# A change to a kernel

A Trainium2 kernel in Tile for eight cores. Each change is traced through the code before it is run; then its result is given, and at the end why.

## The inputs

From the reference program:

~~~python
kernel_name = 'mk_prb_d1_jaxref_r4_f2e13b'
~~~

The reference program's inputs, by name, type and shape, before any split over the cores:

~~~text
L0_attn_x: bfloat16 [16, 512, 256]
L0_attn_w_qkv: bfloat16 [768, 256]
L0_attn_w_out: bfloat16 [256, 256]
L0_ffn_wqkv: bfloat16 [2, 256, 1536]
L0_ffn_q_scale: bfloat16 [2, 64]
L0_ffn_k_scale: bfloat16 [2, 64]
L0_ffn_wo: bfloat16 [2, 512, 256]
L0_ffn_ln_g: bfloat16 [2, 256]
L0_ffn_ln_b: bfloat16 [2, 256]
L0_ffn_w1: bfloat16 [2, 256, 1364]
L0_ffn_b1: bfloat16 [2, 1364]
L0_ffn_w2: bfloat16 [2, 682, 256]
L0_ffn_b2: bfloat16 [2, 256]
~~~

## The kernel

This version passes the check below.

~~~python
import numpy as np
import ml_dtypes
import concourse.bass as bass
import concourse.tile as tile
from concourse import mybir
BF = mybir.dt.bfloat16
F32 = mybir.dt.float32
AF = mybir.ActivationFunctionType
OP = mybir.AluOpType
AX = mybir.AxisListType
CORES = ("core_a", "core_b", "hbm")
NS = 2
L = 512
NT = 4
HID = 682
SHIFT = 30.0
MASKED = -3.0e38
def input_shard_spec():
    return {"L0_attn_x": (CORES, None, None)}
def _bf(a):
    return np.ascontiguousarray(np.asarray(a, dtype=np.float32).astype(ml_dtypes.bfloat16))
def _consts():
    c = {}
    c["ident"] = _bf(np.eye(128))
    d = np.zeros((128, 128), np.float32)
    for b in range(4):
        for i in range(32):
            for j in range(32):
                if i % 16 == j % 16:
                    d[32 * b + i, 32 * b + j] = 1.0
    c["dup"] = _bf(d)
    e0 = np.zeros((128, 128), np.float32)
    e0[0, :] = 1.0
    c["row0"] = _bf(e0)
    c["cmask"] = _bf(np.tile(np.where(np.arange(128)[:, None] > np.arange(128)[None, :], -1e30, 0.0), (1, 2)))
    half = 8
    inv = 1.0 / 10000.0 ** (np.arange(half) / half)
    ang = np.arange(L)[:, None] * inv[None, :]
    cs = np.concatenate([np.cos(ang), np.cos(ang)], -1).T
    sn = np.concatenate([np.sin(ang), np.sin(ang)], -1).T
    blk = np.concatenate([cs, sn], 0)
    c["rope_a"] = _bf(np.tile(blk, (4, 1)))
    hi = np.arange(0, 64, 2, dtype=np.float64)
    inv = 1.0 / 10000.0 ** (hi / 64)
    t = np.arange(L, dtype=np.float64)
    fr = t[:, None] * inv[None, :]
    fr = np.concatenate([fr, fr], -1)
    base = (hi + 0.4 * 64) / (1.4 * 64)
    power = (t - L // 2) / 64.0
    sc = base[None, :] ** power[:, None]
    sc = np.concatenate([sc, sc], -1)
    sgn = np.concatenate([-np.ones(32), np.ones(32)])[None, :]
    tab = np.stack([np.stack([np.cos(fr) * sc, np.cos(fr) / sc], 1),
                    np.stack([sgn * np.sin(fr) * sc, sgn * np.sin(fr) / sc], 1)], 1)
    tab = tab.reshape(NT, 128, 2, 2, 64).transpose(1, 0, 2, 3, 4)
    c["xpos"] = np.ascontiguousarray(tab.astype(np.float32).reshape(128, NT * 256))
    return c
class Kern:
    def __init__(self, tc, ins, outs):
        self.tc, self.nc, self.ins, self.out = tc, tc.nc, ins, outs[0]
    def load(self, pool):
        nc, ins = self.nc, self.ins
        C = _consts()
        Q = [nc.sync, nc.scalar]
        def ext(name, shape, view, dt=BF, q=0, dst=None):
            t = pool.tile(shape, dt, name=name)
            Q[q].dma_start(out=t[:] if dst is None else dst(t), in_=view)
            return t
        def const(name, shape, dt, q):
            return ext(name, shape, nc.inline_tensor(C[name], name="c_" + name)[:, :], dt, q)
        self.x0 = pool.tile([128, NS, NT, 256], BF, name="x0")
        xv = ins["L0_attn_x"][:, :, :].rearrange("s (t p) c -> p s t c", p=128)
        self.lw = [{}, {}]
        def wqkv(l, q):
            self.lw[l]["wqkv"] = ext(f"wqkv{l}", [128, 2, 1536], ins["L0_ffn_wqkv"][l].rearrange("(c p) e -> p c e", p=128), q=q)
        def sc(l, q):
            t = pool.tile([128, 2, 64], BF, name=f"sc{l}")
            for i, n in enumerate(["L0_ffn_q_scale", "L0_ffn_k_scale"]):
                Q[q].dma_start(out=t[:, i, :], in_=ins[n][l:l + 1, :].partition_broadcast(128))
            self.lw[l]["sc"] = t
        def rest(l, q):
            w = self.lw[l]
            w["wo"] = ext(f"wo{l}", [128, 4, 256], ins["L0_ffn_wo"][l].rearrange("(c p) e -> p c e", p=128), q=q)
            r = pool.tile([18, 128], BF, name=f"vrow{l}")
            nc.vector.memset(r[:], 0.0)
            b1 = ins["L0_ffn_b1"]
            for a in range(2):
                o = a * HID
                Q[q].dma_start(out=r[a * 6:a * 6 + 5, :], in_=b1[l, o:o + 640].rearrange("(c p) -> c p", p=128))
                Q[q].dma_start(out=r[a * 6 + 5:a * 6 + 6, :42], in_=b1[l:l + 1, o + 640:o + 682])
            for i, n in enumerate(["L0_ffn_ln_g", "L0_ffn_ln_b", "L0_ffn_b2"]):
                Q[q].dma_start(out=r[12 + 2 * i:14 + 2 * i, :], in_=ins[n][l, :].rearrange("(c p) -> c p", p=128))
            w["vrow"] = r
            w["w1"] = pool.tile([128, 2, 2, HID], BF, name=f"w1{l}")
            for kc in range(2):
                Q[q].dma_start(out=w["w1"][:, kc],
                               in_=ins["L0_ffn_w1"][l][kc * 128:(kc + 1) * 128, :].rearrange("p (a e) -> p a e", a=2))
            w["w2"] = pool.tile([128, 6, 256], BF, name=f"w2{l}")
            Q[q].dma_start(out=w["w2"][:, 0:5, :], in_=ins["L0_ffn_w2"][l][0:640, :].rearrange("(c p) e -> p c e", p=128))
            Q[q].dma_start(out=w["w2"][:42, 5, :], in_=ins["L0_ffn_w2"][l][640:682, :])
        self.bias = {}
        for n, v in (("eps", 1e-5), ("rs", 0.5 * 30 * float(np.log(2.0))), ("sh", -SHIFT)):
            t = pool.tile([128, 1], F32, name="bias_" + n)
            nc.vector.memset(t[:], v)
            self.bias[n] = t
        nc.sync.dma_start(out=self.x0[:, 0], in_=xv[:, 0])
        self.ident = const("ident", [128, 128], BF, 1)
        self.wqkvn = ext("wqkvn", [128, 6, 256], ins["L0_attn_w_qkv"][:, :].rearrange("(c p) d -> p c d", p=128), q=1)
        nc.sync.dma_start(out=self.x0[:, 1], in_=xv[:, 1])
        wq = pool.tile([128, 2, 1536], BF, name="wqkv0")
        wv = ins["L0_ffn_wqkv"][0].rearrange("(c p) e -> p c e", p=128)
        nc.sync.dma_start(out=wq[:, :, 0:1024], in_=wv[:, :, 0:1024])
        self.lw[0]["wqkv"] = wq
        self.rope_a = const("rope_a", [128, L], BF, 1)
        self.dup = const("dup", [128, 128], BF, 1)
        sc(0, 0)
        self.xpos = const("xpos", [128, NT * 256], F32, 0)
        nc.sync.dma_start(out=wq[:, :, 1024:1536], in_=wv[:, :, 1024:1536])
        self.cmask = const("cmask", [128, 256], BF, 0)
        rest(0, 0)
        sc(1, 0)
        wqkv(1, 0)
        self.woutn = ext("woutn", [128, 2, 256], ins["L0_attn_w_out"][:, :].rearrange("(c p) d -> p c d", p=128))
        self.row0 = const("row0", [128, 128], BF, 0)
        rest(1, 0)
        self.b2row = pool.tile([128, 256], BF, name="b2row")
        nc.gpsimd.memset(self.b2row[:], 0.0)
        nc.sync.dma_start(out=self.b2row[0:1, :], in_=ins["L0_ffn_b2"][1:2, :])
        self.rall = pool.tile([128, 2, 128], F32, name="rall")
        self.ones = pool.tile([128, 1], BF, name="ones")
        nc.gpsimd.memset(self.ones[:], 1.0)
        self.tab = [pool.tile([128, NT, 2, 2, 64], BF, name=f"tab{l}") for l in range(2)]
        self.wqk_a = pool.tile([128, 2, 32, 32], BF, name="wqk_a")
        self.wv_a = pool.tile([128, 2, 256], BF, name="wv_a")
        self.wout_a = pool.tile([128, 2, 256], BF, name="wout_a")
    def prep_attn(self, sm):
        nc = self.nc
        for dc in range(2):
            pt = sm.tile([128, 6, 128], BF, name="sm")
            for ec in range(6):
                nc.tensor.transpose(pt[:, ec, :], self.wqkvn[:, ec, dc * 128:(dc + 1) * 128], self.ident[:])
            qk = pt[:, 0:4, :].rearrange("p c (h d) -> p (c h) d", d=16)
            nc.scalar.copy(self.wqk_a[:, dc, :, 0:16], qk)
            nc.vector.tensor_scalar_mul(self.wqk_a[:, dc, :, 16:24], qk[:, :, 8:16], -1.0)
            nc.vector.tensor_copy(self.wqk_a[:, dc, :, 24:32], qk[:, :, 0:8])
            nc.scalar.copy(self.wv_a[:, dc, :], pt[:, 4:6, :].rearrange("p c e -> p (c e)"))
    def prep_out(self, sm):
        nc = self.nc
        pt = sm.tile([128, 2, 2, 128], BF, name="sm")
        for dc in range(2):
            for ec in range(2):
                nc.tensor.transpose(pt[:, dc, ec, :], self.woutn[:, ec, dc * 128:(dc + 1) * 128], self.ident[:])
        nc.vector.tensor_copy(self.wout_a[:], pt[:].rearrange("p a b c -> p a (b c)"))
    def prep_tab(self, l):
        nc, w, t = self.nc, self.lw[l], self.tab[l]
        xp = self.xpos[:].rearrange("p (t a b d) -> p t a b d", t=NT, a=2, b=2)
        for a in range(2):
            nc.gpsimd.tensor_tensor(t[:, :, 0, a, :], xp[:, :, 0, a, :],
                                    w["sc"][:, a:a + 1, :].to_broadcast([128, NT, 64]), OP.mult)
            for hf in range(2):
                nc.gpsimd.tensor_tensor(t[:, :, 1, a, hf * 32:hf * 32 + 32], xp[:, :, 1, a, hf * 32:hf * 32 + 32],
                                        w["sc"][:, a:a + 1, 32 - hf * 32:64 - hf * 32].to_broadcast([128, NT, 32]), OP.mult)
    def prep_vec(self, l, pool, sm):
        nc, w = self.nc, self.lw[l]
        pt = sm.tile([128, 18], BF, name="sm")
        nc.tensor.transpose(pt[:], w["vrow"][:], self.ident[:18, :18])
        w["vecf"] = pool.tile([128, 18], F32, name=f"vecf{l}")
        nc.vector.tensor_copy(w["vecf"][:], pt[:])
    def rstd(self, pool, var, n):
        nc = self.nc
        ln = pool.tile([128, n], F32, name="ln_" + str(n))
        r = pool.tile([128, n], F32, name="rstd_" + str(n))
        nc.scalar.activation(ln[:], var, AF.Ln, bias=self.bias["eps"][:])
        nc.scalar.activation(r[:], ln[:], AF.Exp, scale=-0.5)
        return r
    def body(self, safe, pers, work, big, sm, store):
        nc, tc = self.nc, self.tc
        xT = [[pers.tile([128, 2, 1 + L], BF, name=f"xT{l}{s}") for s in range(NS)] for l in range(2)]
        oT = [pers.tile([128, 4, 1 + L], BF, name=f"oT{s}") for s in range(NS)]
        v65 = [pers.tile([128, NT, 8, 65], BF, name=f"v65_{s}") for s in range(NS)]
        v17 = [pers.tile([128, NT, 16, 17], BF, name=f"v17_{s}") for s in range(NS)]
        aoT = [pers.tile([128, 2, L], BF, name=f"aoT{s}") for s in range(NS)]
        on_a = [pers.tile([128, NT, 256], BF, name=f"ona{s}") for s in range(NS)]
        for s in range(NS):
            for l in range(2):
                nc.gpsimd.memset(xT[l][s][:, :, 0:1], 0.0)
            nc.gpsimd.memset(oT[s][:, :, 0:1], 0.0)
            nc.gpsimd.memset(v65[s][:, :, :, 64:65], 1.0)
            nc.gpsimd.memset(v17[s][:, :, :, 16:17], 1.0)
        mv0 = {}
        def ln0_stats(s):
            mv = mv0[s] = work.tile([128, NT, 2], F32, name="mv0")
            for t in range(NT):
                st = work.tile([128, 6], F32, name="bst0")
                nc.vector.bn_stats(st[:], self.x0[:, s, t, :])
                nc.vector.bn_aggr(mv[:, t, :], st[:])
        def ln0(s):
            mv = mv0[s]
            r = self.rstd(work, mv[:, :, 1], NT)
            for h in range(2):
                pt = sm.tile([128, 2, 2, 128], BF, name="sm")
                for t in (2 * h, 2 * h + 1):
                    xn = work.tile([128, 256], BF, name="xn")
                    nc.vector.tensor_scalar(xn[:], self.x0[:, s, t, :], mv[:, t, 0:1], r[:, t:t + 1], OP.subtract, OP.mult)
                    for c in range(2):
                        nc.tensor.transpose(pt[:, c, t - 2 * h, :], xn[:, c * 128:(c + 1) * 128], self.ident[:])
                nc.scalar.copy(xT[0][s][:, :, 1 + h * 256:257 + h * 256], pt[:].rearrange("p c a t -> p c (a t)"))
        def attn_v(s):
            x = xT[0][s]
            for t in range(NT):
                pv = sm.tile([128, 256], F32, name="sm")
                for c in range(2):
                    nc.tensor.matmul(pv[:], x[:, c, 1 + t * 128:129 + t * 128], self.wv_a[:, c, :], start=c == 0, stop=c == 1)
                cp = nc.vector.tensor_copy if t % 2 else nc.scalar.copy
                cp(v17[s][:, t, :, 0:16], pv[:].rearrange("p (h d) -> p h d", d=16))
        def attn_pre(s, g):
            x = xT[0][s]
            hat = []
            G = {"s": s, "g": g, "hat": hat}
            for w in range(2):
                pq = sm.tile([128, L], F32, name="sm")
                for c in range(2):
                    wt = self.wqk_a[:, c, w * 16 + g * 4:w * 16 + g * 4 + 4, :].rearrange("p h d -> p (h d)")
                    nc.tensor.matmul(pq[:], wt, x[:, c, 1:1 + L], start=c == 0, stop=c == 1)
                hq = work.tile([128, L], BF, name=f"hat{w}")
                nc.vector.tensor_tensor(hq[:], pq[:], self.rope_a[:], OP.mult)
                hat.append(hq)
            return G
        def attn_pre2(G):
            pk = sm.tile([128, L], F32, name="sm")
            nc.tensor.matmul(pk[:], self.dup[:], G["hat"][1][:], start=True, stop=True)
            kd = work.tile([128, L], BF, name="kd")
            nc.vector.tensor_copy(kd[:], pk[:])
            G["kd"] = kd
            G["P"] = [work.tile([128, NT, 2, L], BF, name=f"Pa{p}") for p in range(2)]
        def attn_S(G, i):
            qh, kd, P = G["hat"][0], G["kd"], G["P"]
            kt, p = i // 2, i % 2
            S = big.tile([128, 2, L], F32, name="big")
            if not safe:
                for r in range(2):
                    b = 64 * p + 32 * r
                    nc.tensor.matmul(S[:, r, :], kd[b:b + 32, kt * 128:(kt + 1) * 128], qh[b:b + 32, :],
                                     start=True, stop=True, tile_position=(b, 0))
                G["S"] = S
                return
            for r in range(2):
                b = 64 * p + 32 * r
                nc.tensor.matmul(S[:, r, :], qh[b:b + 32, kt * 128:(kt + 1) * 128], kd[b:b + 32, :],
                                 start=True, stop=True, tile_position=(b, 0))
            for r in range(2):
                m = work.tile([128, 1], F32, name="m_s")
                nc.vector.tensor_reduce(m[:], S[:, r, :], axis=AX.X, op=OP.max)
                nc.vector.tensor_scalar_mul(m[:], m[:], -0.25)
                E = work.tile([128, L], BF, name="E_s")
                nc.scalar.activation(E[:], S[:, r, :], AF.Exp, scale=0.25, bias=m[:])
                pt = sm.tile([128, NT, 128], BF, name="sm")
                for k2 in range(NT):
                    nc.tensor.transpose(pt[:, k2, :], E[:, k2 * 128:(k2 + 1) * 128], self.ident[:])
                nc.vector.tensor_copy(P[p][:, :, r, kt * 128:(kt + 1) * 128], pt[:])
        def attn_E(G, i, S):
            if not safe:
                nc.scalar.activation(G["P"][i % 2][:, i // 2], S[:], AF.Exp, scale=0.25, bias=self.bias["sh"][:])
        def attn_post(G):
            s, g, P = G["s"], G["g"], G["P"]
            po = sm.tile([128, NT, 4, 17], F32, name="sm")
            for p in range(2):
                for r in range(2):
                    h = g * 4 + p * 2 + r
                    for qt in range(NT):
                        for kt in range(NT):
                            nc.tensor.matmul(po[:, qt, p * 2 + r, :], P[p][:, kt, r, qt * 128:(qt + 1) * 128],
                                             v17[s][:, kt, h, :], start=kt == 0, stop=kt == NT - 1)
            ra = self.rall[:, s, g * 16:g * 16 + 16].rearrange("p (q h) -> p q h", q=NT)
            nc.vector.reciprocal(ra, po[:, :, :, 16])
            nc.vector.tensor_tensor(on_a[s][:, :, g * 64:g * 64 + 64].rearrange("p q (h d) -> p q h d", d=16),
                                    po[:, :, :, 0:16], ra.unsqueeze(3).to_broadcast([128, NT, 4, 16]), OP.mult)
        def attn_fin(s):
            pt = sm.tile([128, 2, L], BF, name="sm")
            for t in range(NT):
                for c in range(2):
                    nc.tensor.transpose(pt[:, c, t * 128:(t + 1) * 128], on_a[s][:, t, c * 128:(c + 1) * 128], self.ident[:])
            nc.vector.tensor_copy(aoT[s][:], pt[:])
        qkT = [pers.tile([128, 8, L], BF, name=f"qkT{s}") for s in range(NS)]
        hnT = [pers.tile([128, 2, L], BF, name=f"hnT{s}") for s in range(NS)]
        def p0(l, s, t, d, parts):
            w, x = self.lw[l], xT[l][s]
            xs = [x[:, 0, 1 + t * 128:129 + t * 128], x[:, 1, t * 128:128 + t * 128]]
            d.setdefault("pp", [])
            for a in parts:
                pq = sm.tile([128, 512], F32, name="sm")
                for c in range(2):
                    nc.tensor.matmul(pq[:], xs[c], w["wqkv"][:, c, a * 512:(a + 1) * 512], start=c == 0, stop=c == 1)
                d["pp"].append(pq)
        def p1(l, s, t, d):
            d["qk"] = work.tile([128, 16, 64], BF, name="qk")
            for a in range(2):
                nc.scalar.copy(d["qk"][:, a * 8:a * 8 + 8, :], d["pp"][a][:].rearrange("p (h d) -> p h d", d=64))
        def p1v(l, s, t, d):
            nc.scalar.copy(v65[s][:, t, :, 0:64], d["pp"][2][:].rearrange("p (h d) -> p h d", d=64))
        def p2p(l, s, t, d):
            qk = d["qk"]
            sq = work.tile([128, 16, 64], BF, name="sq", bufs=1)
            nc.gpsimd.tensor_tensor(sq[:], qk[:], qk[:], OP.mult)
            half = work.tile([128, 16, 32], BF, name="half")
            nc.gpsimd.tensor_tensor(half[:], sq[:, :, 0:32], sq[:, :, 32:64], OP.add)
            d["half"] = half
        def p2d(l, s, t, d):
            qk = d["qk"]
            A = work.tile([128, 2, 8, 64], BF, name="ropeA", bufs=1)
            B = work.tile([128, 2, 8, 64], BF, name="ropeB", bufs=1)
            q4 = qk[:].rearrange("p (a h) d -> p a h d", a=2)
            tb = self.tab[l]
            nc.vector.tensor_tensor(A[:], q4, tb[:, t, 0].unsqueeze(2).to_broadcast([128, 2, 8, 64]), OP.mult)
            for hf in range(2):
                nc.vector.tensor_tensor(B[:, :, :, hf * 32:hf * 32 + 32], q4[:, :, :, 32 - hf * 32:64 - hf * 32],
                                        tb[:, t, 1, :, hf * 32:hf * 32 + 32].unsqueeze(2).to_broadcast([128, 2, 8, 32]), OP.mult)
            d["AB"] = A, B
        def p3a(l, s, t, d):
            A, B = d["AB"]
            R = work.tile([128, 1024], BF, name="ropeR")
            nc.gpsimd.tensor_tensor(R[:], A[:].rearrange("p a h d -> p (a h d)"), B[:].rearrange("p a h d -> p (a h d)"), OP.add)
            d["R0"] = R
        def p3b(l, s, t, d):
            ss = work.tile([128, 16], F32, name="ss")
            nc.vector.tensor_reduce(ss[:], d["half"][:], axis=AX.X, op=OP.add)
            nc.vector.tensor_scalar_max(ss[:], ss[:], 1e-24)
            d["ss"] = ss
        def p3c(l, s, t, d):
            ss = d["ss"]
            lg = work.tile([128, 16], F32, name="lg")
            nc.scalar.activation(lg[:], ss[:], AF.Ln, scale=float(2.0 ** 30))
            rn = work.tile([128, 16], F32, name="rn")
            nc.scalar.activation(rn[:], lg[:], AF.Exp, scale=-0.5, bias=self.bias["rs"][:])
            d["rn"] = rn
        def p4(l, s, t, d):
            Q = work.tile([128, 1024], BF, name="qn")
            nc.vector.tensor_tensor(Q[:].rearrange("p (h d) -> p h d", d=64), d["R0"][:].rearrange("p (h d) -> p h d", d=64),
                                    d["rn"][:].unsqueeze(2).to_broadcast([128, 16, 64]), OP.mult)
            d["R"] = Q
        def s2a(l, s, t, d):
            R = d["R"]
            pt = sm.tile([128, 8, 128], BF, name="sm")
            for c in range(8):
                nc.tensor.transpose(pt[:, c, :], R[:, c * 128:(c + 1) * 128], self.ident[:])
            nc.vector.tensor_copy(qkT[s][:, :, t * 128:(t + 1) * 128], pt[:])
            d["ron"] = work.tile([128, 8, 64], BF, name="ron")
            d["P"] = []
        def s2b(l, s, t, d, m):
            T = qkT[s]
            wins = [t - 1, t] if t > 0 else [t]
            nw = len(wins)
            P = work.tile([128, 2, 2, 2, 128], BF, name=f"Pl{m}")
            if not safe:
                S = big.tile([128, 2, 2, 2, 128], F32, name="big")
                for r in range(2):
                    nc.tensor.matmul(S[:, r, :, nw - 1, :], self.ident[:], self.cmask[:, 0:256].rearrange("p (a b) -> p a b", a=2),
                                     start=True, stop=False, skip_group_check=True)
                for c2 in range(2):
                    c = 2 * m + c2
                    for wi, kw in enumerate(wins):
                        for r in range(2):
                            b = 64 * r
                            nc.tensor.matmul(S[:, r, c2, wi, :], T[b:b + 64, 4 + c, kw * 128:(kw + 1) * 128],
                                             T[b:b + 64, c, t * 128:(t + 1) * 128], start=False, stop=True, tile_position=(b, 0),
                                             skip_group_check=True)
                d["S", m] = S
            else:
                for c2 in range(2):
                    c = 2 * m + c2
                    for r in range(2):
                        b = 64 * r
                        S = sm.tile([128, 2, 128], F32, name="sm")
                        for wi, kw in enumerate(wins):
                            nc.tensor.matmul(S[:, wi, :], T[b:b + 64, c, t * 128:(t + 1) * 128],
                                             T[b:b + 64, 4 + c, kw * 128:(kw + 1) * 128], start=True, stop=True, tile_position=(b, 0))
                        Z = work.tile([128, 2, 128], F32, name="Z_s")
                        nc.vector.tensor_scalar_mul(Z[:, 0:nw, :], S[:, 0:nw, :], 8.0)
                        for wi, kw in enumerate(wins):
                            sg = 1 if kw == t else -1
                            nc.gpsimd.affine_select(Z[:, wi, :], Z[:, wi, :], pattern=[[-sg, 128]], compare_op=OP.is_ge,
                                                    fill=MASKED, base=0, channel_multiplier=sg)
                        mx = work.tile([128, 1], F32, name="m_s")
                        nc.vector.tensor_reduce(mx[:], Z[:, 0:nw, :], axis=AX.XY, op=OP.max)
                        nc.vector.tensor_scalar_sub(Z[:, 0:nw, :], Z[:, 0:nw, :], mx[:])
                        nc.vector.tensor_scalar_max(Z[:, 0:nw, :], Z[:, 0:nw, :], -1e4)
                        E = work.tile([128, 2, 128], BF, name="E2_s")
                        nc.scalar.activation(E[:, 0:nw, :], Z[:, 0:nw, :], AF.Exp)
                        pt = sm.tile([128, 2, 128], BF, name="sm")
                        for wi in range(nw):
                            nc.tensor.transpose(pt[:, wi, :], E[:, wi, :], self.ident[:])
                        nc.vector.tensor_copy(P[:, r, c2, 0:nw, :], pt[:, 0:nw, :])
            d["P"].append(P)
        def s2e(l, s, t, d, m):
            if safe:
                return
            nw = 2 if t > 0 else 1
            P, S = d["P"][m], d["S", m]
            nc.scalar.activation(P[:, :, :, 0:nw, :], S[:, :, :, 0:nw, :], AF.Exp, scale=8.0)
            if nw == 2:
                v = P[:, :, :, 0, :]
                nc.gpsimd.affine_select(v, v, pattern=[[0, 2], [0, 2], [-1, 128]], compare_op=OP.is_ge, fill=0.0,
                                        base=0, channel_multiplier=1)
        def s3a(l, s, t, d):
            wins = [t - 1, t] if t > 0 else [t]
            nw = len(wins)
            ron = d["ron"]
            for m in range(2):
                P = d["P"][m]
                po = sm.tile([128, 4, 65], F32, name="sm")
                for c2 in range(2):
                    for r in range(2):
                        j = c2 * 2 + r
                        for wi, kw in enumerate(wins):
                            nc.tensor.matmul(po[:, j, :], P[:, r, c2, wi, :], v65[s][:, kw, m * 4 + j, :],
                                             start=wi == 0, stop=wi == nw - 1)
                o = 64 + (l * NT + t) * 8 + m * 4
                rr = self.rall[:, s, o:o + 4]
                nc.vector.reciprocal(rr, po[:, :, 64])
                nc.vector.tensor_tensor(ron[:, m * 4:m * 4 + 4, :], po[:, :, 0:64],
                                        rr.unsqueeze(2).to_broadcast([128, 4, 64]), OP.mult)
        def s3b(l, s, t, d):
            ron = d["ron"]
            pt = sm.tile([128, 4, 128], BF, name="sm")
            for c in range(4):
                nc.tensor.transpose(pt[:, c, :], ron[:, 2 * c:2 * c + 2, :].rearrange("p h d -> p (h d)"), self.ident[:])
            d["pt"] = pt
        def s3c(l, s, t, d):
            nc.scalar.copy(oT[s][:, :, 1 + t * 128:129 + t * 128], d["pt"][:])
        def s4a(l, s, t, d):
            w, x = self.lw[l], xT[l][s]
            ph = sm.tile([128, 256], F32, name="sm")
            for hf in range(2):
                a = t * 128 + 1 - hf
                cs = slice(hf * 128, hf * 128 + 128)
                for c in range(4):
                    nc.tensor.matmul(ph[:, cs], oT[s][:, c, a:a + 128], w["wo"][:, c, cs], start=c == 0, stop=False)
                nc.tensor.matmul(ph[:, cs], x[:, hf, a:a + 128], self.ident[:], start=False, stop=True)
            st = work.tile([128, 6], F32, name="bst")
            nc.vector.bn_stats(st[:], ph[:])
            mv = work.tile([128, 2], F32, name="mv")
            nc.vector.bn_aggr(mv[:], st[:])
            d["ph"], d["mv"] = ph, mv
        def p11(l, s, t, d):
            ph, mv = d["ph"], d["mv"]
            d["r"] = self.rstd(work, mv[:, 1:2], 1)
        def p11b(l, s, t, d):
            ph, mv, r = d["ph"], d["mv"], d["r"]
            hn = work.tile([128, 256], BF, name="hn")
            nc.vector.tensor_scalar(hn[:], ph[:], mv[:, 0:1], r[:], OP.subtract, OP.mult)
            d["hn"] = hn
        def p12(l, s, t, d):
            hn = d["hn"]
            pt = sm.tile([128, 2, 128], BF, name="sm")
            for c in range(2):
                nc.tensor.transpose(pt[:, c, :], hn[:, c * 128:(c + 1) * 128], self.ident[:])
            d["pt"] = pt
        def p12b(l, s, t, d):
            w, pt = self.lw[l], d["pt"]
            for c in range(2):
                nc.vector.tensor_scalar(hnT[s][:, c, t * 128:(t + 1) * 128], pt[:, c, :], w["vecf"][:, 12 + c:13 + c],
                                        w["vecf"][:, 14 + c:15 + c], OP.mult, OP.add)
        glu = [pers.tile([128, 6, L], BF, name=f"glu")] * NS
        HP = [128, 128, 128, 128, 128, HID - 640]
        def ffn1(l, s, j, tail=False):
            w, n = self.lw[l], HP[j]
            if tail or j % 2:
                pa = [sm.tile([128, L], F32, name="sm") for _ in range(2)]
            else:
                pp = big.tile([128, 2, L], F32, name="big")
                pa = [pp[:, 0, :], pp[:, 1, :]]
            for a in (1, 0):
                for c in range(2):
                    nc.tensor.matmul(pa[a][:n, :], w["w1"][:, c, a, j * 128:j * 128 + n], hnT[s][:, c, :],
                                     start=c == 0, stop=c == 1)
            ge = work.tile([128, L], BF, name="ge")
            nc.scalar.activation(ge[:n, :], pa[1][:n, :], AF.Gelu, bias=w["vecf"][:n, 6 + j:7 + j])
            nc.vector.scalar_tensor_tensor(glu[s][:n, j, :], pa[0][:n, :], w["vecf"][:n, j:j + 1], ge[:n, :], OP.add, OP.mult)
        def ffn2_mid(l, s, c):
            w, x = self.lw[l], xT[l][s]
            cs = slice(c * 128, c * 128 + 128)
            px = sm.tile([128, L], F32, name="sm")
            nc.tensor.matmul(px[:], self.ident[:], x[:, c, 1:1 + L], start=True, stop=False)
            for k in range(4):
                nc.tensor.matmul(px[:], w["wo"][:, k, cs], oT[s][:, k, 1:1 + L], start=False, stop=False)
            for j in range(6):
                nc.tensor.matmul(px[:], w["w2"][:HP[j], j, cs], glu[s][:HP[j], j, :], start=False, stop=j == 5)
            nc.vector.tensor_scalar_add(xT[l + 1][s][:, c, 1:1 + L], px[:], w["vecf"][:, 16 + c:17 + c])
        def out_base(s, t, px):
            w, x = self.lw[1], xT[1][s]
            ts = slice(t * 128, t * 128 + 128)
            ts1 = slice(1 + t * 128, 129 + t * 128)
            nc.tensor.matmul(px, self.ident[:], self.x0[:, s, t, :], start=True, stop=False)
            nc.tensor.matmul(px, self.row0[:], self.b2row[:], start=False, stop=False)
            for c in range(2):
                nc.tensor.matmul(px, aoT[s][:, c, ts], self.wout_a[:, c, :], start=False, stop=False)
                nc.tensor.matmul(px[:, c * 128:c * 128 + 128], x[:, c, ts1], self.ident[:], start=False, stop=False)
            for k in range(4):
                nc.tensor.matmul(px, oT[s][:, k, ts1], w["wo"][:, k, :], start=False, stop=False)
        def out_glu(s, t, j, px):
            ts = slice(t * 128, t * 128 + 128)
            nc.tensor.matmul(px, glu[s][:HP[j], j, ts], self.lw[1]["w2"][:HP[j], j, :], start=False, stop=j == 5)
        def gather(s):
            ev = [work.tile([128, 8, 2, 256], BF, name=f"Pa{p}") for p in range(2)]
            return ev
        def flag():
            a = work.tile([128, 256], BF, name="okl")
            ra = self.rall[:].rearrange("p s c -> p (s c)")
            nc.vector.tensor_single_scalar(a[:], ra, R_LO, op=OP.is_ge)
            b = work.tile([128, 256], BF, name="okh")
            nc.vector.scalar_tensor_tensor(b[:], ra, R_HI, a[:], OP.is_le, OP.mult)
            m = work.tile([128, 1], F32, name="okm")
            nc.vector.tensor_reduce(m[:], b[:], axis=AX.X, op=OP.min)
            f = work.tile([128, 1], BF, name="bad")
            nc.vector.tensor_scalar(f[:], m[:], -1.0, 1.0, OP.mult, OP.add)
            ef = work.tile([128, 8, 1], BF, name="bads")
            return f, ef
        def flag_count(ef):
            pc = sm.tile([1, 8], F32, name="sm")
            nc.tensor.matmul(pc[:], self.ones[:], ef[:].rearrange("p r f -> p (r f)"), start=True, stop=True)
            cnt = work.tile([1, 1], F32, name="badn")
            nc.vector.tensor_reduce(cnt[:], pc[:], axis=AX.X, op=OP.add)
            ci = work.tile([1, 1], mybir.dt.int32, name="badi")
            nc.vector.tensor_copy(ci[:], cnt[:])
            return ci
        def send(s, ev, ob, put=None, fl=None):
            so = [e[:] for e in ev] + ([fl[1][:]] if fl else [])
            with tc.collective(replica_groups=[list(range(8))], shared_outs=so, sems=len(so)) as cc:
                if fl:
                    cc.remote_dma_broadcast_einops(fl[1][:], fl[0][:], remote_sem=cc.sems[2], repeat="R p f -> S p R f")
                    cc.wait_inc(cc.sems[2], 16, acquire=[fl[1][:]])
                for p in range(2):
                    if put:
                        put(p)
                    cc.remote_dma_broadcast_einops(ev[p][:].rearrange("p r t c -> p r (t c)"), ob[:, 2 * p:2 * p + 2, :].rearrange("p t c -> p (t c)"),
                                                   remote_sem=cc.sems[p], repeat="R p f -> S p R f")
                for p in range(2):
                    cc.wait_inc(cc.sems[p], 16, acquire=[ev[p][:]])
                    for t in range(2):
                        store(s, 2 * p + t, ev[p][:, :, t, :])
        groups = [(s, g) for s in range(NS) for g in range(4)]
        live = {}
        jobs = [(l, s, t, {}) for l in range(2) for s in range(NS) for t in range(NT)]
        n = len(jobs)
        hooks = []
        def hook(k=1):
            while hooks and k:
                hooks.pop(0)()
                k -= 1
        class Big:
            def __init__(self, k):
                self.gi, self.i = k // 8, k % 8
            def S(self):
                if self.i == 0:
                    hook(99)
                G = live[self.gi]
                attn_S(G, self.i)
                self.t = G.get("S")
            def E(self):
                gi, i = self.gi, self.i
                attn_E(live[gi], i, self.t)
                if i == 1 and gi:
                    hooks.append(lambda: attn_post(live[gi - 1]))
                    if groups[gi - 1][1] == 3:
                        hooks.append(lambda: attn_fin(groups[gi - 1][0]))
                if i == 3 and gi + 1 < len(groups):
                    hooks.append(lambda: live.__setitem__(gi + 1, attn_pre(*groups[gi + 1])))
                if i == 4 and gi + 1 < len(groups):
                    hooks.append(lambda: attn_pre2(live[gi + 1]))
                if i == 7 and gi + 1 == len(groups):
                    hooks.append(lambda: attn_post(live[gi]))
                    hooks.append(lambda: attn_fin(groups[gi][0]))
        class Loc:
            def __init__(self, j, m):
                self.j, self.m = j, m
            def S(self):
                s2b(*self.j, self.m)
            def E(self):
                s2e(*self.j, self.m)
        def is_ffn(i):
            return 4 <= i and jobs[i - 4][2] == NT - 1 if i - 4 < n else False
        slots, nb = [], 0
        for i in range(n + 4):
            kinds = ["F", 0, 1, "F", "F", "F"]
            if i == 0:
                kinds = ["F", "F", "F"]
            elif is_ffn(i):
                kinds = ["F", 0, 1, "F", None, None]
            out = []
            for kd in kinds:
                it = None
                if kd == "F":
                    if nb < 64:
                        it = Big(nb)
                        nb += 1
                elif kd is not None and 2 <= i < n + 2:
                    it = Loc(jobs[i - 2], kd)
                out.append(it)
            slots.append(out)
        assert nb == 64
        seq = [x for o in slots for x in o if x]
        pos = [0]
        def X(it, hold=False):
            if it is None:
                return
            assert seq[pos[0]] is it
            pos[0] += 1
            if pos[0] < len(seq) and not hold:
                seq[pos[0]].S()
            it.E()
        obs = [pers.tile([128, NT, 256], BF, name=f"ob{s}") for s in range(NS)]
        def out_tile(s, t):
            px = sm.tile([128, 256], F32, name="sm")
            out_base(s, t, px[:])
            for j in range(6):
                out_glu(s, t, j, px[:])
            nc.vector.tensor_copy(obs[s][:, t, :], px[:])
        if safe:
            for s in range(NS):
                ln0_stats(s)
                ln0(s)
                attn_v(s)
                for g in range(4):
                    G = attn_pre(s, g)
                    attn_pre2(G)
                    for i in range(8):
                        attn_S(G, i)
                    attn_post(G)
                attn_fin(s)
                for l in range(2):
                    for t in range(NT):
                        J = (l, s, t, {})
                        p0(*J, (0, 1, 2))
                        for fn in (p1, p1v, p2d, p2p, p3a, p3b, p3c, p4, s2a):
                            fn(*J)
                        for m in range(2):
                            s2b(*J, m)
                        for fn in (s3a, s3b, s3c, s4a, p11, p11b, p12, p12b):
                            fn(*J)
                    for j in range(6):
                        ffn1(l, s, j)
                    nc.scalar.preload_act_table_set("natural_log_exp_and_others")
                    if l == 0:
                        for c in range(2):
                            ffn2_mid(l, s, c)
                for t in range(NT):
                    out_tile(s, t)
                send(s, gather(s), obs[s])
            return
        mid = None
        E = mybir.EngineType
        with tc.manual_schedule(engines={E.Activation, E.PE, E.DVE, E.Pool}):
            ln0_stats(0)
            ln0(0)
            ln0_stats(1)
            if not safe:
                self.prep_tab(0)
            for i in range(n + 4):
                T = [jobs[i - k] if 0 <= i - k < n else None for k in range(5)]
                xs = slots[i]
                def go(fn, k, *x):
                    if T[k]:
                        fn(*T[k], *x)
                done = T[4] if is_ffn(i) else None
                if i == 0:
                    go(p0, 0, (0, 1))
                    if not safe:
                        self.prep_attn(sm)
                    go(p0, 0, (2,))
                    go(p1, 0)
                    live[0] = attn_pre(*groups[0])
                    attn_pre2(live[0])
                    seq[0].S()
                    go(p2d, 0)
                    go(p2p, 0)
                    X(xs[0])
                    go(p1v, 0)
                    X(xs[1])
                    attn_v(0)
                    X(xs[2])
                    ln0(1)
                    continue
                pen, last = i == n + 2, i == n + 3
                go(s3b, 3)
                go(p12, 4)
                if pen:
                    pb = [big.tile([128, 2, L], F32, name="big") for _ in range(2)]
                    px = [pb[t // 2][:, t % 2, 0:256] for t in range(NT)]
                    out_base(1, 0, px[0])
                go(p3a, 1)
                go(p3b, 1)
                go(p12b, 4)
                X(xs[0])
                go(s3c, 3)
                if mid:
                    ffn2_mid(*mid, 0)
                    go(s4a, 3)
                else:
                    go(p0, 0, (0, 1))
                X(xs[1])
                go(p3c, 1)
                if mid:
                    ffn2_mid(*mid, 1)
                else:
                    go(p0, 0, (2,))
                    go(p1, 0)
                go(p4, 1)
                if not mid:
                    go(s4a, 3)
                if pen:
                    for t in range(1, NT):
                        out_base(1, t, px[t])
                X(xs[2])
                if mid:
                    go(p0, 0, (0, 1, 2))
                else:
                    go(p1v, 0)
                go(p11, 3)
                hook()
                X(xs[3], hold=bool(done))
                if mid:
                    go(p1, 0)
                go(s2a, 1)
                if i in (n, n + 1):
                    out_tile(0, 2 * (i - n))
                go(p2p, 0)
                go(s3a, 2)
                hook()
                X(xs[4])
                if mid:
                    go(p1v, 0)
                go(p11b, 3)
                if i in (n, n + 1):
                    out_tile(0, 2 * (i - n) + 1)
                go(p2d, 0)
                hook()
                X(xs[5])
                mid = None
                if i == n + 1:
                    hook(99)
                    fl = flag()
                    send(0, gather(0), obs[0], fl=fl)
                    ci = flag_count(fl[1])
                if done:
                    for j in range(6):
                        ffn1(done[0], done[1], j, last)
                        if last and j:
                            for t in range(NT):
                                out_glu(1, t, j - 1, px[t])
                    nc.scalar.preload_act_table_set("natural_log_exp_and_others")
                    if done[0] == 0:
                        mid = done[0], done[1]
                    if pos[0] < len(seq):
                        seq[pos[0]].S()
                if last:
                    def put(p):
                        for t in range(2 * p, 2 * p + 2):
                            out_glu(1, t, 5, px[t])
                            (nc.scalar.copy if t % 2 else nc.vector.tensor_copy)(obs[1][:, t, :], px[t])
                    send(1, gather(1), obs[1], put)
                if i == 2 and not safe:
                    self.prep_vec(0, pers, sm)
                if i == 3:
                    attn_v(1)
                if i == 4 and not safe:
                    self.prep_tab(1)
                    self.prep_out(sm)
                    self.prep_vec(1, pers, sm)
        return ci
R_LO, R_HI = 1e-35, 1e30
def kernel(tc, ins, outs):
    nc = tc.nc
    out = outs[0]
    k = Kern(tc, ins, outs)
    with tc.sbuf_pool(name="const", bufs=1) as cp, tc.sbuf_pool(name="pers", bufs=1) as pers, \
            tc.sbuf_pool(name="work", bufs=2) as work, \
            tc.psum_pool(name="big", bufs=2) as big, tc.psum_pool(name="sm", bufs=4) as sm:
        k.load(cp)
        nc.scalar.preload_act_table_set("natural_log_exp_and_others")
        ov = out[:, :, :].rearrange("(r s) (t p) c -> s t p r c", s=NS, p=128)
        def store(s, t, src):
            nc.sync.dma_start(out=ov[s, t], in_=src)
        ci = k.body(False, pers, work, big, sm, store)
        v = nc.values_load(ci[0:1, 0:1], min_val=0, max_val=1024)
        with tc.If(v > 0):
            k.body(True, pers, work, big, sm, store)
~~~

## The check

Each version is built for the chip and then run in the instruction-level simulator with its race detector on. The run must end, and the outputs must be finite and agree with the reference within bounds. A version can fail by a data race, a semaphore race, a deadlock, NaN or inf, wrong values, a read of memory that it has not written, or a refusal by the build. The simulator fills memory that was never written with NaN and refuses most reads of bytes that still belong to an earlier tile. Tile gives a tile its slot at its first write; tiles of one tag take their slots in the order in which the code first writes them, while other ready work may be reordered; a deadlock over slots is found when the kernel is built.

## Change 1, to the kernel above

~~~diff
--- before.py
+++ after.py
@@ -32,7 +32,6 @@
     e0 = np.zeros((128, 128), np.float32)
     e0[0, :] = 1.0
     c["row0"] = _bf(e0)
-    c["cmask"] = _bf(np.tile(np.where(np.arange(128)[:, None] > np.arange(128)[None, :], -1e30, 0.0), (1, 2)))
     half = 8
     inv = 1.0 / 10000.0 ** (np.arange(half) / half)
     ang = np.arange(L)[:, None] * inv[None, :]
@@ -87,7 +86,7 @@
             for a in range(2):
                 o = a * HID
                 Q[q].dma_start(out=r[a * 6:a * 6 + 5, :], in_=b1[l, o:o + 640].rearrange("(c p) -> c p", p=128))
-                Q[q].dma_start(out=r[a * 6 + 5:a * 6 + 6, :42], in_=b1[l:l + 1, o + 640:o + 682])
+                Q[q].dma_start(out=r[a * 6 + 5:a * 6 + 6, a * 64:a * 64 + 42], in_=b1[l:l + 1, o + 640:o + 682])
             for i, n in enumerate(["L0_ffn_ln_g", "L0_ffn_ln_b", "L0_ffn_b2"]):
                 Q[q].dma_start(out=r[12 + 2 * i:14 + 2 * i, :], in_=ins[n][l, :].rearrange("(c p) -> c p", p=128))
             w["vrow"] = r
@@ -116,7 +115,6 @@
         sc(0, 0)
         self.xpos = const("xpos", [128, NT * 256], F32, 0)
         nc.sync.dma_start(out=wq[:, :, 1024:1536], in_=wv[:, :, 1024:1536])
-        self.cmask = const("cmask", [128, 256], BF, 0)
         rest(0, 0)
         sc(1, 0)
         wqkv(1, 0)
@@ -164,6 +162,9 @@
         nc, w = self.nc, self.lw[l]
         pt = sm.tile([128, 18], BF, name="sm")
         nc.tensor.transpose(pt[:], w["vrow"][:], self.ident[:18, :18])
+        w["w15"] = pool.tile([128, 2, 2, 64], BF, name=f"w15{l}")
+        nc.gpsimd.memset(w["w15"][:], 0.0)
+        nc.gpsimd.tensor_copy(w["w15"][:, :, :, 0:42], w["w1"][:, :, :, 640:682])
         w["vecf"] = pool.tile([128, 18], F32, name=f"vecf{l}")
         nc.vector.tensor_copy(w["vecf"][:], pt[:])
     def rstd(self, pool, var, n):
@@ -353,17 +354,13 @@
             P = work.tile([128, 2, 2, 2, 128], BF, name=f"Pl{m}")
             if not safe:
                 S = big.tile([128, 2, 2, 2, 128], F32, name="big")
-                for r in range(2):
-                    nc.tensor.matmul(S[:, r, :, nw - 1, :], self.ident[:], self.cmask[:, 0:256].rearrange("p (a b) -> p a b", a=2),
-                                     start=True, stop=False, skip_group_check=True)
                 for c2 in range(2):
                     c = 2 * m + c2
                     for wi, kw in enumerate(wins):
                         for r in range(2):
                             b = 64 * r
                             nc.tensor.matmul(S[:, r, c2, wi, :], T[b:b + 64, 4 + c, kw * 128:(kw + 1) * 128],
-                                             T[b:b + 64, c, t * 128:(t + 1) * 128], start=False, stop=True, tile_position=(b, 0),
-                                             skip_group_check=True)
+                                             T[b:b + 64, c, t * 128:(t + 1) * 128], start=True, stop=True, tile_position=(b, 0))
                 d["S", m] = S
             else:
                 for c2 in range(2):
@@ -397,10 +394,11 @@
             nw = 2 if t > 0 else 1
             P, S = d["P"][m], d["S", m]
             nc.scalar.activation(P[:, :, :, 0:nw, :], S[:, :, :, 0:nw, :], AF.Exp, scale=8.0)
-            if nw == 2:
-                v = P[:, :, :, 0, :]
-                nc.gpsimd.affine_select(v, v, pattern=[[0, 2], [0, 2], [-1, 128]], compare_op=OP.is_ge, fill=0.0,
-                                        base=0, channel_multiplier=1)
+            for wi in range(nw):
+                v = P[:, :, :, wi, :]
+                sg = 1 if wi < nw - 1 else -1
+                nc.gpsimd.affine_select(v, v, pattern=[[0, 2], [0, 2], [-sg, 128]], compare_op=OP.is_ge, fill=0.0,
+                                        base=0, channel_multiplier=sg)
         def s3a(l, s, t, d):
             wins = [t - 1, t] if t > 0 else [t]
             nw = len(wins)
@@ -465,16 +463,24 @@
         def ffn1(l, s, j, tail=False):
             w, n = self.lw[l], HP[j]
             if tail or j % 2:
-                pa = [sm.tile([128, L], F32, name="sm") for _ in range(2)]
+                pa = [sm.tile([128, L], F32, name="sm")[:] for _ in range(1 if j == 5 else 2)]
             else:
                 pp = big.tile([128, 2, L], F32, name="big")
                 pa = [pp[:, 0, :], pp[:, 1, :]]
-            for a in (1, 0):
+            go = slice(0, n)
+            if j == 5:
+                pa = [pa[0], pa[0]]
+                go = slice(64, 64 + n)
                 for c in range(2):
-                    nc.tensor.matmul(pa[a][:n, :], w["w1"][:, c, a, j * 128:j * 128 + n], hnT[s][:, c, :],
+                    nc.tensor.matmul(pa[0], w["w15"][:, c].rearrange("p a e -> p (a e)"), hnT[s][:, c, :],
                                      start=c == 0, stop=c == 1)
+            else:
+                for a in (1, 0):
+                    for c in range(2):
+                        nc.tensor.matmul(pa[a], w["w1"][:, c, a, j * 128:j * 128 + n], hnT[s][:, c, :],
+                                         start=c == 0, stop=c == 1)
             ge = work.tile([128, L], BF, name="ge")
-            nc.scalar.activation(ge[:n, :], pa[1][:n, :], AF.Gelu, bias=w["vecf"][:n, 6 + j:7 + j])
+            nc.scalar.activation(ge[:n, :], pa[1][go, :], AF.Gelu, bias=w["vecf"][go, 6 + j:7 + j])
             nc.vector.scalar_tensor_tensor(glu[s][:n, j, :], pa[0][:n, :], w["vecf"][:n, j:j + 1], ge[:n, :], OP.add, OP.mult)
         def ffn2_mid(l, s, c):
             w, x = self.lw[l], xT[l][s]
@@ -781,6 +787,6 @@
         def store(s, t, src):
             nc.sync.dma_start(out=ov[s, t], in_=src)
         ci = k.body(False, pers, work, big, sm, store)
-        v = nc.values_load(ci[0:1, 0:1], min_val=0, max_val=1024)
+        v = nc.values_load(ci[0:1, 0:1], skip_runtime_bounds_check_because="only compared with zero")
         with tc.If(v > 0):
             k.body(True, pers, work, big, sm, store)
~~~

### Trace

1. The hunks, in order.
- a. `_consts`: the `cmask` table is removed.
- b. `rest`: the 42-value tail of `b1` goes to `r[a*6+5, a*64:a*64+42]`; for a=1 this is row 11, columns 64:106.
- c. `load`: the `cmask` DMA and tile are removed.
- d. `prep_vec`: new tile `w15{l}` [128,2,2,64] bf16 in `pers`, with a gpsimd memset and a gpsimd copy from `w1[:, :, :, 640:682]`.
- e. `s2b`: the mask matmuls are removed; the score matmuls into `S` (tag `big`) become `start=True, stop=True`, without `skip_group_check`.
- f. `s2e`: `affine_select` now runs on every window, with sign `sg`.
- g. `ffn1`: j=5 uses one `sm` tile and two matmuls from `w15`; Gelu reads partitions 64:106.
- h. `values_load` gets a new keyword in place of the bounds.

2. Hunks a and c. `self.cmask` had one reader, the matmuls removed in e. The safe branch masks through `MASKED` and `affine_select`. The removed DMA fed no other tile, and no use of the name is left.

3. Hunk b. `r` is [18,128] and is zeroed by `nc.vector.memset(r[:], 0.0)`. For a=0 the target is `r[5, 0:42]`, as before. For a=1 it is `r[11, 64:106]`, inside 128 columns. The transpose in `prep_vec` turns column p of `r` into partition p, so `vecf[64:106, 11]` holds the gate bias. Does anything still read `vecf[0:42, 11]`? Column `6 + j` is read only by the Gelu, and for j=5 it reads `vecf[go, 11]` with `go = slice(64, 106)`. Writer and reader agree.

4. Hunk d. The memset covers all of `w15`; the copy overwrites columns 0:42 of each half, 42 elements from `640:682`. Both operands are in SBUF, which GpSimd may use. Each partition is written twice by the core that owns it, and Tile tracks the overlap as write after write. Is `w15` written before its first read? `prep_vec(0)` runs at the end of i=2 and `prep_vec(1)` at the end of i=4. `is_ffn` first holds at i=7 (`jobs[3]`, t=3), and for layer 1 at i=15. The safe body does not call `prep_vec` but finds `w["w15"]` from the first pass, as it finds `vecf`. `pers` has one slot per name and the names differ by layer, so no slot wait appears. Growth is 2·2·64·2 = 512 B per layer, 1024 B, less 512 B of `cmask`: small. On the Pool queue `prep_vec(0)` waits for the `w1` DMAs, which depend on no compute.

5. Hunk e, banks. `S` is [128,2,2,2,128] fp32: 4096 B, two banks, and `r` selects the bank (2·2·128·4 = 2048 B). Row tile b=0 writes bank 0 and b=64 writes bank 1, the same placement as before. The removed full-array matmuls carried the wait for the `big` slot; the first score matmul is now the first write and takes it.

6. Hunk e, flags. Does `start=True` harm an earlier block of the same bank? For t=1, m=0, bank 0 receives (c2,wi) = (0,0), (0,1), (1,0), (1,1) at columns 0, 128, 256, 384. The Trainium skill, "PSUM — Partial Sum Buffer", states that a first matmul clears the written bits of the bank and leaves the data, and that several non-accumulating writes packed in one bank this way are fine. Every group here opens and stops in one instruction, so no two groups are open together. For t=0, `wins=[0]`: only wi=0 is written, and Exp reads `0:nw` = 0:1. All bytes read were written.

7. Hunk f, overflow. The diagonal block now reaches `Exp(scale=8.0)` unmasked. Can a masked entry (key after query) become inf? The q table scales by base^p and the k table by base^-p, with p = (t−256)/64. The smallest base is 25.6/89.6 = 0.2857. For k−q = 127 the factor is 3.5^(127/64), about 12. q and k are normalised to unit length, so with unit scales the argument is at most about 96, above the fp32 limit near 88.7. That bound needs both vectors aligned in the one lowest-frequency-index pair of 32. For spread vectors the argument has a deviation of a few units. The values of `q_scale` and `k_scale` are not printed, so this remains a risk and not a finding. `affine_select` replaces masked entries with the fill.

8. Hunk f, signs. Partitions of `P` are keys and the last axis is queries, since `T[..., 4 + c, kw...]` is the stationary operand. For t=2, wi=0: `sg=1`, the value is k − q ≥ 0, identical to the old line. For wi=1: `sg=-1`, pattern step +1, channel multiplier −1, the value is q − k ≥ 0. The old mask put −1e30 where partition > column, so it kept k ≤ q: the same set. For t=0, nw=1, `0 < 0` is false, `sg=-1`, causal. A negative multiplier is an operand the safe branch already builds. The denominators come from the ones column of `v65` after masking, so `rall` is unchanged.

9. Hunk g, j<5. n=128, so `pa[a]` equals `pa[a][:n, :]`; `pa` entries are now access patterns in both branches. For j=5, `j % 2` is 1, so the `sm` branch is always taken with one tile. The stationary operand `w15[:, c]` is [128, 128]: columns 0:42 value weights, 64:106 gate weights, zeros elsewhere. The output fills 128 partitions × 512 fp32, one bank, with c=0 starting and c=1 stopping.

10. Hunk g, readers. Gelu reads PSUM partitions 64:106 and bias partitions 64:106, and writes `ge[0:42]`. Is an output on other partitions than the input legal on ScalarE? The Trainium skill does not say. Starts 64 and 0 are quadrant boundaries, each span of 42 stays inside one half, and bias and input share their start. The following `scalar_tensor_tensor` has `pa[0][:42]` in PSUM, `vecf[:42, 5]` and `ge[:42]` in SBUF, all starting at partition 0, which meets the same-start rule in the Trainium skill, "VectorE: DVE Perf Modes". ScalarE and VectorE read one bank, both in quadrant range order: VectorE needs `ge`, so it follows the Gelu. One `sm` tile fewer lowers slot pressure, also with `last`, where `px` lives in `big`.

11. Hunk h. The source of `values_load` is not printed. `ci` is still written by `flag_count` before the load and `v` is only compared with zero.

12. Weighing. No traced line gives a certain fault. Possible ones, in the order met: a build refusal of the new keyword or of the partition-shifted Gelu, then inf from the unmasked Exp. The riskiest new access is `pa[1][go, :]`; it is closed by the `w15` layout of [2,64] per chunk, the DMA to `a * 64:a * 64 + 42`, and the `ge` dependency that orders VectorE behind it. The forecast is a pass.

Verdict before the run: it passes the check (chance of passing: 74 in 100).

### Result

The version produced NaN or inf.

~~~text
concourse.bass_interp.WorkerFailure: Worker process crashed during simulation: 1 (exit code 1), 8 (exit code 1)
Worker 1 raised bass_rust.NonfiniteError: dt.float32@big_3277_set:[[1024, 128], [1, 1024]]_acted has 1 nonfinite elements, 0.000762939453125%
(The other workers' errors are in this exception's `raised`, and on stderr.)
~~~

## Trying a fix

Step 7 found this. The one nonfinite element in `big_3277_set`'s [1024, 128] by [1, 1024] view is 1/131072, the printed 0.000762939453125%: one unmasked future key in `s2e`'s `nw == 2` Exp. Removing `s2b`'s mask matmuls exposed it; clamping diagonal scores before Exp, at `nw` 1 or 2, bounds it.

~~~diff
--- before.py
+++ after.py
@@ -362,4 +362,6 @@
                             nc.tensor.matmul(S[:, r, c2, wi, :], T[b:b + 64, 4 + c, kw * 128:(kw + 1) * 128],
                                              T[b:b + 64, c, t * 128:(t + 1) * 128], start=True, stop=True, tile_position=(b, 0))
+                dg = S[:, :, :, nw - 1, :]
+                nc.vector.tensor_scalar(dg, dg, 10.0, -1e4, OP.min, OP.max)
                 d["S", m] = S
             else:
~~~

With the clamp the diagonal argument is at most 80, so Exp stays near 5.5e34, finite in bf16, and `affine_select` then clears future keys. Allowed keys decay with distance, so with ordinary scales they stay below 10. The in-place PSUM access follows the matmuls and precedes Exp in code order, adding no tile. The partition-shifted Gelu and the bounds-free load may not have been reached yet, which leaves moderate risk. Chance of passing: 84 in 100.

The patched version passed the check.

The pass confirms the cause: the patch touches only `s2b`'s scores, so `attn_E`, whose full `big` tile has the same shape, is ruled out. It shows the shifted Gelu and the new load accepted, but tests neither hunk alone; nothing was run on a chip. The patch removes the inf by bounding the Exp argument, and keeps the change; the final masked entries of `P` are 0 either way, through `affine_select`. It gives up a direct matmul-to-Exp handover, and allowed diagonal scores above 10 would be capped.

## Why change 1 failed

The rule comes from the message: a nonfinite activation result stops the run, before `affine_select` can replace it. Before the change, −1e30 seeded by the `cmask` matmuls made this Exp give 0 on future keys; the previous window's keys come before the query, where the factor is below 1.

On a chip the select would overwrite that masked entry with `fill=0.0` before `s3a` reads `P` (not run), so only the checker objects.

The trace in hindsight. Step 7 reached the cause, with correct numbers (0.2857, about 12, 96 against 88.7), and then let it go: "For spread vectors the argument has a deviation of a few units" and "this remains a risk and not a finding". It judged a typical entry, while one extreme entry is enough. The code gives 8128 masked entries per diagonal block, × 8 heads × 16 jobs × 8 cores, about 8.3 million, but the count alone does not explain the inf. The values of `q_scale` and `k_scale`, which are not printed, scale both the deviation and the bound, and a bound above the limit was left open.

The closing line, "`affine_select` replaces masked entries with the fill", assumed that only the final `P` counts, though the check lists NaN or inf as a failure and `s2e` runs the Exp before the select. Step 12 listed the inf after the new keyword and the partition-shifted Gelu, and called the Gelu's read the riskiest new access; the patched version keeps both.

To carry over. When a mask moves from before an Exp to after it, bound the Exp argument over the entries that used to be masked, including position-dependent scaling. A bound above about 88.7, or one that rests on scale values not shown, leaves an inf possible at the activation, and one inf stops the run whatever overwrites it later.
